# Masked cross-attention with gated feed-forward layers over sixteen two-batch tiles

A Trainium2 kernel in raw Bass, and a series of changes to it. Each change is traced through the code, then its result is given.

The kernel handles 32 batches as sixteen tiles of two and overlaps the attention of later tiles with the feed-forward part of the current tile. The tensor engine writes projections, scores and feed-forward products into the PSUM tensors `F`, `G` and `S`. The Vector and Activation engines evacuate them and do masking, softmax, normalisation and gating, Pool casts weights and computes inverse deviations, and the sync engine issues DMAs. The low halves of the weights are inspected, and a flag selects either the path with cast weights or a general path that reloads the raw weights. Ordering between engines comes from semaphores, whose per-tile wait values `at(name, tile, k)` computes as a per-tile stride times the tile index plus `k`.

## The inputs

The reference program's inputs, by name, type and shape:

~~~text
x: float32 [32, 128, 256]
ctx_2048: float32 [32, 128, 512]
mask_BxS2_fk1: float32 [32, 128]
L0_xattn_W_src: float32 [512, 512]
L0_xattn_b_src: float32 [512]
L0_xattn_W_tgt: float32 [256, 256]
L0_xattn_b_tgt: float32 [256]
L0_xattn_W_out: float32 [256, 512]
L0_xattn_b_out: float32 [256]
L0_ffn_w1_w: float32 [1024, 256]
L0_ffn_w1_s: float32 [1024]
L0_ffn_w2_w: float32 [1024, 256]
L0_ffn_w2_s: float32 [1024]
L0_ffn_h1_w: float32 [1024, 1024]
L0_ffn_h1_s: float32 [1024]
L0_ffn_h2_w: float32 [1024, 1024]
L0_ffn_h2_s: float32 [1024]
L0_ffn_w3_w: float32 [256, 1024]
L0_ffn_w3_s: float32 [256]
~~~

## The kernel

This version passes the check below. Parts that the changes do not touch are left out, as marked.

~~~python
import numpy as np
import concourse.bass as bass
from concourse import mybir
from contextlib import ExitStack
F32, F32R, I32 = mybir.dt.float32, mybir.dt.float32r, mybir.dt.int32
U16, BF16 = mybir.dt.uint16, mybir.dt.bfloat16
ALU, ACT, AX = mybir.AluOpType, mybir.ActivationFunctionType, mybir.AxisListType
P = 128
B, D, DC, HID = 32, 256, 512, 1024
HEADS, DH = 8, 32
NB = 2
T = NB * P
TILES = B // NB
KD, KC, KH = D // P, DC // P, HID // P
ROWS = P // DH
SCALE = 1.0 / float(np.sqrt(DH))
EPS = 1e-5
CH = 1024
CHUNKS = 2 * KD + 2 * KH + KH * D // CH
EARLY = 2 * KD
WARM = 10
PAD = 8
MASKED = -3.0e38
PER = dict(
# ... lines 25 to 33 left out
def program(nc, x, ctxT, mask_row, mask_col, wsT, wvT, wtT, woT, b_cols, b_v, b_out, w1T, w2T, h1T, h2T,
            w3T, s_cols, s3, out):
    st = ExitStack()
    with st:
        def sb(name, shape, dt=F32):
            return st.enter_context(nc.sbuf_tensor(name, shape, dt))
# ... lines 40 to 48 left out
        WK, WV = sb("WK", [P, KC, D]), sb("WV", [P, KC, D])
        WQ, WO = sb("WQ", [P, KD, D]), sb("WO", [P, 2 * KD, D])
# ... lines 51 to 72 left out
        p_dram = [nc.dram_tensor(f"p_dram{j}", (ROWS, P, HEADS * DH), F32, kind="Internal").ap() for j in range(NB)]
# ... lines 74 to 86 left out
        def cT_of(a):
            return cT_1 if isinstance(a, int) and a == 1 else cT[:]
        def x_of(a):
            return x_in_1 if isinstance(a, int) and a == 1 else x_in[:]
        def mrow_of(a):
            return mrow_1 if isinstance(a, int) and a == 1 else mrow[:]
        F = [st.enter_context(nc.psum_tensor(f"F{i}", [P, 2, T], F32)) for i in range(2)]
        G = [st.enter_context(nc.psum_tensor(f"G{i}", [P, 2 * T], F32)) for i in range(2)]
        S = st.enter_context(nc.psum_tensor("S", [P, ROWS, NB, KD, P], F32))
        def s_bank(r):
            return S[:, r].rearrange("p j c s -> p (j c s)")
        def f_bank(i):
            return F[i][:].rearrange("p h t -> p (h t)")
        p_banks = [[s_bank(0), s_bank(1)], [f_bank(0), f_bank(1)]]
        tail_banks = [s_bank(2), s_bank(3)]
        o_banks = [G[0][:], s_bank(0)]
        def xt_bank(a):
            return f_bank(0) if isinstance(a, int) and a == 1 else G[0][:]
        def q_bank(a):
            return f_bank(1) if isinstance(a, int) and a == 1 else G[0][:]
        def v_bank(a):
            return f_bank(0) if isinstance(a, int) and a == 0 else G[1][:]
        def gate_banks(q):
            if q % 2:
                return F[0][:], F[1][:]
            return G[0][:].rearrange("p (h t) -> p h t", h=2), G[1][:].rearrange("p (h t) -> p h t", h=2)
        def sem(name):
            return st.enter_context(nc.semaphore(name))
# ... lines 115 to 196 left out
        def at(name, tile, k):
            value = tile * PER[name] + k
            return max(value, 0) if isinstance(value, int) else value
        big = ((w1T, W1_raw, W1), (w2T, W2_raw, W2), (h1T, H1_raw, H1), (h2T, H2_raw, H2), (w3T, W3_raw, W3))
        chunks = [(src[:, k:k + CH // W.shape[2], :], raw[:, k:k + CH // W.shape[2], :], W[:, k:k + CH // W.shape[2], :])
                  for src, raw, W in big for k in range(0, W.shape[1], CH // W.shape[2])]
        assert len(chunks) == CHUNKS
        on_act = [0, 1, 2, 3, 4, 5, 8, 9, 10, 11, 12, 13, 14, 15, 16]
        on_dve = [6, 7, 17, 18, 20]
        on_pool = [19, 21]
        def wait_x(engine, a):
            if isinstance(a, int) and a == 1:
                engine.wait_ge(x_loaded_1, 16)
            else:
                engine.wait_ge(x_loaded, 16 if isinstance(a, int) and a == 0 else at("x_loaded", a - 1, 16))
        def wait_ctx(engine, a):
            if isinstance(a, int) and a == 1:
                engine.wait_ge(ctx_loaded_1, 16)
            else:
                engine.wait_ge(ctx_loaded, 16 if isinstance(a, int) and a == 0 else at("ctx_loaded", a - 1, 16))
        def wait_mrow(engine, a):
            if isinstance(a, int) and a == 1:
                engine.wait_ge(mrow_loaded_1, 16)
            else:
                engine.wait_ge(mrow_loaded, 16 if isinstance(a, int) and a == 0 else at("mrow_loaded", a - 1, 16))
        def low_halves(n):
            return chunks[n][1].bitcast(U16).rearrange("p k (m two) -> p (k m) two", two=2)[:, :, 0]
        block = st.enter_context(nc.Block())
        @block.sync
        def _(sp):
# ... lines 227 to 235 left out
            def load_mask_col(m):
                sp.wait_ge(v_ready, at("v_ready", m - 1, 2))
                sp.dma_start(mcol[:], mask_col[bass.ds(m, 1)].rearrange("o p n -> (o p) n")).then_inc(mcol_loaded, 16)
# ... lines 239 to 255 left out
            def tile(f, a, m):
                if m is not None:
                    load_ctx(m)
                    load_mask_row(m)
                if a is not None:
                    turn_p(a, 0)
                    turn_p(a, 1)
                if m is not None:
                    load_mask_col(m)
                    load_x(m)
                store(f)
# ... lines 267 to 292 left out
            load_chunks(range(EARLY + KH, CHUNKS))
            sp.dma_start(s3_bc[:], s3.broadcast_to([P, D])).then_inc(s3_loaded, 16)
            sp.wait_ge(flag_ready, 1)
            early_exact = sp.value_load(flag[0:1, 0:1], min_val=0, max_val=1)
            with sp.If(early_exact):
                sp.sem_inc(raw_loaded, 32)
            with sp.Else():
                sp.wait_ge(chunk_cast, EARLY)
                for src, raw, _ in big[:2]:
                    sp.dma_start(raw[:], src).then_inc(raw_loaded, 16)
            load_mask_col(1)
            sp.wait_ge(flag_ready, 2)
            all_exact = sp.value_load(flag[0:1, 1:2], min_val=0, max_val=1)
            with sp.If(all_exact):
                sp.sem_inc(raw_loaded, 80)
            with sp.Else():
                sp.wait_ge(chunk_cast, CHUNKS)
                sp.wait_ge(up_done, at("up_done", 0, 4))
                sp.wait_ge(raw_loaded, 32)
                for src, raw, _ in big:
                    sp.dma_start(raw[:], src).then_inc(raw_loaded, 16)
            load_mask_col(2)
            tile(0, 1, 3)
            with sp.Fori(1, TILES - 3) as i:
                tile(i, i + 1, i + 3)
            tile(TILES - 3, TILES - 2, None)
            tile(TILES - 2, TILES - 1, None)
            tile(TILES - 1, None, None)
            for j in range(NB):
                sp.wait_ge(stored[j], at("stored", TILES, 0))
        @block.tensor
        def _(pe):
            mm = nc.tensor.matmul
            def transposes_x(a):
                pe.wait_ge(xn_ready, at("xn_ready", a, 2))
                if isinstance(a, int) and a == 1:
                    pe.wait_ge(ptA_ready, 2)
                elif not isinstance(a, int) or a > 1:
                    pe.wait_ge(sil_ready, at("sil_ready", a - 2, KH - 2))
                for j in range(NB):
                    for c in range(KD):
                        ins = nc.tensor.transpose(xt_bank(a)[:, c * T + j * P:c * T + (j + 1) * P],
                                                  xn[:, j, c * P:(c + 1) * P], ident[:])
                ins.then_inc(xt_done, 1)
            def project_k(a, c):
                pe.wait_ge(wk_loaded, 16)
                wait_ctx(pe, a)
                if isinstance(a, int) and a == 1:
                    pe.wait_ge(kT_ready, at("kT_ready", 0, 2))
                elif not isinstance(a, int) or a > 1:
                    pe.wait_ge(g_ready, at("g_ready", a - 2, KH - 2))
                    if isinstance(a, int) and a == 2:
                        pe.wait_ge(vb_ready, at("vb_ready", 1, 1))
                for k in range(KC):
                    ins = mm(G[1][:, c * T:(c + 1) * T], WK[:, k, c * P:(c + 1) * P], cT_of(a)[:, k, :],
                             start=k == 0, stop=k == KC - 1)
                ins.then_inc(k_done, 1)
            def project_q(a):
                pe.wait_ge(xnT_ready, at("xnT_ready", a, 1))
                pe.wait_ge(wq_loaded, 16)
                if isinstance(a, int) and a == 1:
                    pe.wait_ge(ptV_ready, 2)
                for c in range(KD):
                    for k in range(KD):
                        ins = mm(q_bank(a)[:, c * T:(c + 1) * T], WQ[:, k, c * P:(c + 1) * P], xnT[:, k, :],
                                 start=k == 0, stop=k == KD - 1)
                ins.then_inc(q_done, 1)
            def project_v(a):
                pe.wait_ge(wv_loaded, 16)
                wait_ctx(pe, a)
                if not isinstance(a, int) or a > 0:
                    pe.wait_ge(kT_ready, at("kT_ready", a, 2))
                if isinstance(a, int) and a == 1:
                    pe.wait_ge(g_ready, at("g_ready", 0, KH - 2))
                for j in range(NB):
                    for k in range(KC):
                        ins = mm(v_bank(a)[:, j * D:(j + 1) * D], cT_of(a)[:, k, j * P:(j + 1) * P], WV[:, k, :],
                                 start=k == 0, stop=k == KC - 1)
                ins.then_inc(v_done, 1)
            def scores(a):
                pe.wait_ge(qT_ready, at("qT_ready", a, 2))
                pe.wait_ge(masked, at("masked", a - 1, 2))
                if isinstance(a, int) and a == 1:
                    pe.wait_ge(x2_ready, at("x2_ready", 0, 2))
                for c in range(KD):
                    pe.wait_ge(kT_ready, at("kT_ready", a, c + 1))
                    for j in range(NB):
                        for r in range(ROWS):
                            rows = slice(r * DH, (r + 1) * DH)
                            ins = mm(S[:, r, j, c, :], qT[rows, c, j * P:(j + 1) * P],
                                     kT[rows, c, j * P:(j + 1) * P], start=True, stop=True)
                ins.then_inc(scores_done, 1)
            def transpose_p_0(j):
                pe.wait_ge(probs_ready, at("probs_ready", 0, j + 1))
                if j == 0:
                    pe.wait_ge(masked, at("masked", 0, 2))
# ... lines 389 to 472 left out
            def gate_up(f, q, general):
                gate_bank, up_bank = gate_banks(q)
                pe.wait_ge(x2_ready, at("x2_ready", f, 2))
                if q == 1 and isinstance(f, int) and f == 0:
                    pe.wait_ge(xnT_ready, at("xnT_ready", 1, 1))
                elif q == 1:
                    pe.wait_ge(scaled[0], at("scaled", f - 1, 1))
                elif q > 1:
                    pe.wait_ge(sil_ready, at("sil_ready", f, 2 * q - 2))
                for h in range(2):
                    cols = slice((2 * q + h) * P, (2 * q + h + 1) * P)
                    ins = ffn_group(gate_bank[:, h, :], (W1, W1_raw), cols, x2h, x2l, general)
                ins.then_inc(gate_done, 1)
                if q == 0 and isinstance(f, int) and f == 0:
                    pe.wait_ge(kT_ready, at("kT_ready", 1, 2))
                elif q == 1 and isinstance(f, int) and f == 0:
                    pe.wait_ge(qT_ready, at("qT_ready", 1, 2))
                elif q == 1:
                    pe.wait_ge(scaled[1], at("scaled", f - 1, 1))
                elif q > 1:
                    pe.wait_ge(g_ready, at("g_ready", f, 2 * q - 2))
                for h in range(2):
                    cols = slice((2 * q + h) * P, (2 * q + h + 1) * P)
                    ins = ffn_group(up_bank[:, h, :], (W2, W2_raw), cols, x2h, x2l, general)
                ins.then_inc(up_done, 1)
            def middle(f, q, half, general):
                W, hi, lo = ((H1, H1_raw), hAh, hAl) if q < 8 else ((H2, H2_raw), hBh, hBl)
                if half == 0 and q in (4, 8) and isinstance(f, int) and f == 0:
                    pe.wait_ge(chunk_cast, EARLY + (q // 4) * KH)
                if half == 0 and q == 4:
                    pe.wait_ge(sil_ready, at("sil_ready", f, KH))
                elif half == 0 and q == 5:
                    pe.wait_ge(g_ready, at("g_ready", f, KH))
                elif half == 0:
                    pe.wait_ge(gelu_ready, at("gelu_ready", f, 2 * (q - 5)))
                m = 2 * (q % 4) + half
                def ready(k):
                    if m == 0 and k % 2 == 0:
                        pe.wait_ge(h_ready, at("h_ready", f, q - 4 + k // 2 + 1))
                ins = ffn_group(F[q % 2][:, half, :], W, slice(m * P, (m + 1) * P), hi, lo, general, ready)
                if half:
                    ins.then_inc(mid_done, 1)
            def ffn_out(f, general):
                if isinstance(f, int) and f == 0:
                    pe.wait_ge(chunk_cast, CHUNKS)
                for j, ks in ((0, range(6)), (1, range(6)), (0, (6, 7)), (1, (6, 7))):
                    if ks[0] == 0:
                        pe.wait_ge(gelu_ready, at("gelu_ready", f, 14 + 2 * j))
                    for k in ks:
                        if j == 0 and k % 2 == 0:
                            pe.wait_ge(h_ready, at("h_ready", f, 8 + k // 2 + 1))
                        for q, h in enumerate((hAh, hAl)):
                            first, last = k == 0 and q == 0, k == KH - 1 and q == 1
# ... lines 526 to 528 left out
                            else:
                                ins = mm(F[j][:, 0, :], lhsT, W3[:, k, :], start=first, stop=last)
                    if ks[-1] == KH - 1:
                        ins.then_inc(out_done, 1)
            def gates_part(f, a, n, general):
                first = isinstance(f, int) and f == 0
                if a is not None and not first:
                    scores(a)
                for q in range(4):
                    gate_up(f, q, general)
                    if first and q == 0:
                        scores(1)
                if first:
                    project_v(1)
                if n is not None:
                    transposes_x(n)
                    project_k(n, 0)
                    project_k(n, 1)
                    project_q(n)
                    project_v(n)
            def middle_part(f, a, general):
                for q in range(4, 12):
                    for half in range(2):
                        if a is not None and (q, half) == (8, 0):
                            attend(a)
                            out_proj(a)
                        if a is not None and (q, half) == (10, 0):
                            transpose_x2(a)
                        middle(f, q, half, general)
                ffn_out(f, general)
            def first_gates(general):
                transpose_p_0(0)
                out_proj_x_0(0)
                attend_0(0)
                out_proj_x_0(1)
                transpose_p_0(1)
                out_proj_u_0(0)
                attend_0(1)
                out_proj_u_0(1)
                transposes_x(1)
                project_k(1, 1)
                transpose_x2_0(0)
                transpose_x2_0(1)
                project_q(1)
                gates_part(0, 1, 2, general)
            def tiles(general):
                middle_part(0, 1, general)
                with pe.Fori(1, TILES - 2) as i:
                    gates_part(i, i + 1, i + 2, general)
                    middle_part(i, i + 1, general)
                gates_part(TILES - 2, TILES - 1, None, general)
                middle_part(TILES - 2, TILES - 1, general)
                gates_part(TILES - 1, None, None, general)
                middle_part(TILES - 1, None, general)
            pe.wait_ge(consts_ready, 4)
            for _ in range(WARM):
                mm(F[0][:, 0, 0:P], ident[:], ident[:], start=True, stop=True)
            transposes_x(0)
            project_q(0)
            project_k(0, 0)
            project_k(0, 1)
# ... lines 590 to 594 left out
            with pe.If(early_exact):
                pe.wait_ge(chunk_cast, EARLY)
                first_gates(False)
                pe.wait_ge(flag_ready, 2)
                all_exact = pe.value_load(flag[0:1, 1:2], min_val=0, max_val=1)
                with pe.If(all_exact):
                    tiles(False)
                with pe.Else():
                    pe.wait_ge(raw_loaded, 112)
                    tiles(True)
            with pe.Else():
                pe.wait_ge(raw_loaded, 32)
                first_gates(True)
                pe.wait_ge(raw_loaded, 112)
                tiles(True)
        @block.scalar
        def _(act):
            fn = nc.scalar.activation
            def silu(f, q):
                gate_bank, _ = gate_banks(q)
                for p in (2 * q, 2 * q + 1):
                    if not isinstance(f, int):
                        act.wait_ge(g_ready, at("g_ready", f, max(p - 3, 0)))
                    act.wait_ge(gate_done, at("gate_done", f, q + 1))
                    if isinstance(f, int) and (f or p > 3):
                        act.wait_ge(g_ready, at("g_ready", f, max(p - 3, 0)))
                    fn(sil[:, p % 4, :], gate_bank[:, p % 2, :], ACT.Silu, scale=scols[:, p:p + 1]).then_inc(sil_ready, 1)
            def gelu(f, q):
                act.wait_ge(h_ready, at("h_ready", f, q - 1))
                act.wait_ge(mid_done, at("mid_done", f, q - 3))
                for m in (0, 1):
                    col = KH + 2 * q + m
                    fn(g[:, q % 2, m, :], F[q % 2][:, m, :], ACT.Gelu,
                       scale=scols[:, col:col + 1]).then_inc(gelu_ready, 1)
            def copy_xnT(a):
                act.wait_ge(xt_done, at("xt_done", a, 1))
                act.wait_ge(q_done, at("q_done", a - 1, 1))
                act.wait_ge(xnO_ready, at("xnO_ready", a - 1, 1))
                fn(xnT[:].rearrange("p c t -> p (c t)"), xt_bank(a), ACT.Copy).then_inc(xnT_ready, 1)
# ... lines 634 to 637 left out
            def exps(a, j):
                act.wait_ge(negmax_ready, at("negmax_ready", a, j + 1))
                for r in range(ROWS):
                    for c in range(KD):
                        h = r * KD + c
                        ins = fn(pr[j][:, r, c, :], pr[j][:, r, c, :], ACT.Exp, bias=nmx[:, j, h:h + 1],
                                 scale=SCALE, accum_out=den[:, j, h:h + 1])
                ins.then_inc(exp_ready, 1)
            def scale_v(a):
                act.wait_ge(vb_ready, at("vb_ready", a, 1))
                act.wait_ge(mcol_loaded, at("mcol_loaded", a, 16))
                act.wait_ge(av_done, at("av_done", a - 1, 2))
                for j in range(NB):
                    fn(v[:, j, :], vb[:, j, :], ACT.Copy, scale=mcol[:, j:j + 1]).then_inc(v_ready, 1)
            def copy_pT_0(j):
                act.wait_ge(pt_done, 2 * j + 1)
# ... lines 654 to 665 left out
            def x2_hi(a):
                act.wait_ge(x2t_done, at("x2t_done", a, 2))
                act.wait_ge(up_done, at("up_done", a - 1, 4))
                fn(x2h[:].rearrange("p c t -> p (c t)"), G[0][:], ACT.Copy).then_inc(x2hi_ready, 2)
            def look(ns):
                for n in ns:
                    act.wait_ge(chunk_loaded[n], 16)
                    looked = on_act.index(n)
                    act.wait_ge(act_looked, max(looked - 1, 0))
                    fn(look_out[:, looked % 2, :], low_halves(n), ACT.Copy,
                       accum_out=low_bits[:, n:n + 1]).then_inc(act_looked, 1)
            def tile(f, a, n):
                first = isinstance(f, int) and f == 0
                for q in range(4):
                    silu(f, q)
                    if first:
                        look(on_act[6 + q:7 + q])
                if first:
                    look(on_act[10:12])
                if n is not None:
                    copy_xnT(n)
                if first:
                    look(on_act[12:15])
                if a is not None:
                    exps(a, 0)
                    exps(a, 1)
                if first:
                    scale_v(1)
                for q in range(4, 12):
                    gelu(f, q)
                    if a is not None and q == 7:
                        copy_upd(a)
                        if n is not None:
                            scale_v(n)
                    if n is not None and q == 8:
                        keep_xnT(n)
                    if a is not None and q == 9:
                        x2_hi(a)
            act.wait_ge(consts_ready, 2)
            fn(act_set[:], neg_half[:, 0:1], ACT.Exp).then_inc(act_set_ready, 1)
            copy_xnT(0)
# ... lines 707 to 727 left out
        def _(dve):
            V = nc.vector
            def keep_residual(f):
                dve.wait_ge(x1_ready, at("x1_ready", f, 2))
                dve.wait_ge(y_ready, at("y_ready", f - 1, 2))
                V.tensor_copy(res[:], x1[:]).then_inc(res_ready, 1)
            def ln1_stats(a):
                wait_x(dve, a)
                for j in range(NB):
                    V.bn_stats(st1[:, j, :], x_of(a)[:, j, :]).then_inc(stats1, 1)
                dve.wait_ge(stats1, at("stats1", a, 2))
                dve.sem_inc(stats_seen, 1)
                for j in range(NB):
                    V.bn_aggr(mv1[:, j, :], st1[:, j, :]).then_inc(stats1, 1)
                dve.wait_ge(stats1, at("stats1", a, 4))
                V.tensor_scalar_add(ve1[:], mv1[:, :, 1], EPS).then_inc(veps1, 1)
            def ln1_apply(a):
                dve.wait_ge(rstd1, at("rstd1", a, 1))
                dve.wait_ge(xt_done, at("xt_done", a - 1, 1))
                for j in range(NB):
                    V.tensor_scalar(xn[:, j, :], x_of(a)[:, j, :], mv1[:, j, 0:1], rs1[:, j:j + 1],
                                        ALU.subtract, ALU.mult).then_inc(xn_ready, 1)
            def mask_bias(a):
                wait_mrow(dve, a)
                V.tensor_scalar(mbias[:], mrow_of(a), 0.0, MASKED, ALU.is_equal, ALU.mult).then_inc(mask_bias_ready, 1)
            def bias_mask_k(a):
                wait_mrow(dve, a)
                dve.wait_ge(scores_done, at("scores_done", a - 1, 1))
                dve.wait_ge(k_done, at("k_done", a, 2))
                for c in range(KD):
                    V.scalar_tensor_tensor(kT[:, c, :], G[1][:, c * T:(c + 1) * T], bcols[:, c:c + 1],
                                           mrow_of(a), ALU.add, ALU.mult).then_inc(kT_ready, 1)
            def bias_mask_q(a):
                dve.wait_ge(q_done, at("q_done", a, 1))
                wait_mrow(dve, a)
                dve.wait_ge(scores_done, at("scores_done", a - 1, 1))
                for c in range(KD):
                    V.scalar_tensor_tensor(qT[:, c, :], q_bank(a)[:, c * T:(c + 1) * T], bcols[:, KD + c:KD + c + 1],
                                           mrow_of(a), ALU.add, ALU.mult).then_inc(qT_ready, 1)
            def bias_v(a):
                dve.wait_ge(v_done, at("v_done", a, 1))
                dve.wait_ge(v_ready, at("v_ready", a - 1, 2))
                dve.wait_ge(bv_loaded, 16)
                V.tensor_tensor(vb[:], G[1][:].rearrange("p (j n) -> p j n", j=NB),
                                    bv_bc[:].unsqueeze(1).broadcast_to([P, NB, D]), ALU.add).then_inc(vb_ready, 1)
            def bias_v_0():
                dve.wait_ge(v_done, at("v_done", 0, 1))
                dve.wait_ge(bv_masked, 1)
                dve.wait_ge(vb_ready, at("vb_ready", 0, 1))
                for j in range(NB):
                    V.scalar_tensor_tensor(v[:, j, :], v_bank(0)[:, j * D:(j + 1) * D], mcol[:, j:j + 1], vb[:, j, :],
                                           ALU.mult, ALU.add).then_inc(v_ready, 1)
            def mask_scores(a, j):
                dve.wait_ge(scores_done, at("scores_done", a, 1))
                dve.wait_ge(av_done, at("av_done", a - 1, 2))
                dve.wait_ge(mask_bias_ready, at("mask_bias_ready", a, 1))
                bias = mbias[:, j * P:(j + 1) * P].unsqueeze(1).unsqueeze(1).broadcast_to([P, ROWS, KD, P])
                V.tensor_tensor(pr[j][:], S[:, :, j, :, :], bias, ALU.add).then_inc(masked, 1)
            def row_max(a, j):
                dve.wait_ge(masked, at("masked", a, j + 1))
                V.tensor_reduce(mx[:, j, :], pr[j][:].rearrange("p r c s -> p (r c) s"),
                                AX.X, ALU.max).then_inc(max_ready, 1)
                dve.wait_ge(max_ready, at("max_ready", a, j + 1))
                dve.wait_ge(exp_ready, at("exp_ready", a - 1, j + 1))
                V.tensor_scalar_mul(nmx[:, j, :], mx[:, j, :], -SCALE).then_inc(negmax_ready, 1)
            def normalise(a, j):
                dve.wait_ge(exp_ready, at("exp_ready", a, j + 1))
                V.reciprocal(rden[:, j, :], den[:, j, :]).then_inc(recip, 1)
                dve.wait_ge(recip, at("recip", a, j + 1))
                p8 = pr[j][:].rearrange("p r c s -> p (r c) s")
                V.tensor_tensor(p8, p8, rden[:, j, :].unsqueeze(2).broadcast_to([P, HEADS, P]),
                                ALU.mult).then_inc(probs_ready, 1)
            def copy_pT_0(j):
                dve.wait_ge(pt_done, 2 * j + 2)
                V.tensor_copy(pr[j][:, :, 1, :], p_banks[j][1].rearrange("p (r t) -> p r t", r=ROWS)).then_inc(ptV_ready, 1)
            def turn_blocks(a, j):
                dve.wait_ge(probs_ready, at("probs_ready", a, j + 1))
                dve.wait_ge(p_written[j], at("p_written", a - 1, 0))
                V.transpose(pb[j][:].rearrange("p s (h b) -> p h s b", b=DH),
                            pr[j][:].rearrange("p r c (s b) -> p (r c) s b", b=DH)).then_inc(pb_ready, 1)
# ... lines 808 to 822 left out
            def x2_lo_0(j):
                dve.wait_ge(x2hi_ready, at("x2hi_ready", 0, j + 1))
                part = slice(j * P, (j + 1) * P)
                V.tensor_tensor(x2l[:, :, part], tail_banks[j][:, 0:KD * P].rearrange("p (c t) -> p c t", c=KD),
                                x2h[:, :, part].bitcast(F32), ALU.subtract).then_inc(x2_ready, 1)
            def residual_ln2_stats(a):
                dve.wait_ge(o_done, at("o_done", a, 2))
                dve.wait_ge(xb_ready, at("xb_ready", a, 2))
                V.tensor_tensor(x1[:], G[1][:].rearrange("p (j n) -> p j n", j=NB), xb[:], ALU.add).then_inc(x1_ready, 2)
                dve.wait_ge(x1_ready, at("x1_ready", a, 2))
                for j in range(NB):
                    V.bn_stats(st2[:, j, :], x1[:, j, :]).then_inc(stats2, 1)
                dve.wait_ge(stats2, at("stats2", a, 2))
                dve.sem_inc(stats_seen, 1)
                for j in range(NB):
                    V.bn_aggr(mv2[:, j, :], st2[:, j, :]).then_inc(stats2, 1)
                dve.wait_ge(stats2, at("stats2", a, 4))
                V.tensor_scalar_add(ve2[:], mv2[:, :, 1], EPS).then_inc(veps2, 2)
            def ln2_apply(a):
                dve.wait_ge(rstd2, at("rstd2", a, 2))
                dve.wait_ge(x2t_done, at("x2t_done", a - 1, 2))
                for j in range(NB):
                    V.tensor_scalar(xn2[:, j, :], x1[:, j, :], mv2[:, j, 0:1], rs2[:, j:j + 1],
                                        ALU.subtract, ALU.mult).then_inc(xn2_ready, 1)
            def x2_lo(a):
                dve.wait_ge(x2hi_ready, at("x2hi_ready", a, 2))
                dve.wait_ge(up_done, at("up_done", a - 1, 4))
                V.tensor_tensor(x2l[:].rearrange("p c t -> p (c t)"), G[0][:],
                                x2h[:].rearrange("p c t -> p (c t)").bitcast(F32), ALU.subtract).then_inc(x2_ready, 2)
            def gate_times_up(f, q):
                _, up_bank = gate_banks(q)
                dve.wait_ge(up_done, at("up_done", f, q + 1))
                dve.wait_ge(h_ready, at("h_ready", f, max(q - 1, 0)))
                for p in (2 * q, 2 * q + 1):
                    dve.wait_ge(sil_ready, at("sil_ready", f, p + 1))
                    V.scalar_tensor_tensor(g[:, q % 2, p % 2, :], up_bank[:, p % 2, :], scols[:, KH + p:KH + p + 1],
                                               sil[:, p % 4, :], ALU.mult, ALU.mult).then_inc(g_ready, 1)
            def split(f, q):
                hi, lo = ((hAh, hAl), (hBh, hBl), (hAh, hAl))[q // 4]
                pair = slice(2 * (q % 4), 2 * (q % 4) + 2)
                if q < 4:
                    dve.wait_ge(g_ready, at("g_ready", f, 2 * q + 2))
                    dve.wait_ge(out_done, at("out_done", f - 1, 2))
                elif q < 8:
                    dve.wait_ge(gelu_ready, at("gelu_ready", f, 2 * (q - 4) + 2))
                    dve.wait_ge(mid_done, at("mid_done", f - 1, 8))
                    if q == 4 and isinstance(f, int) and f == 0:
                        dve.wait_ge(xb_ready, at("xb_ready", 1, 2))
                else:
                    dve.wait_ge(gelu_ready, at("gelu_ready", f, 2 * (q - 4) + 2))
                    dve.wait_ge(mid_done, at("mid_done", f, 4))
                V.tensor_copy(hi[:, pair, :], g[:, q % 2, :, :]).then_inc(hi_ready, 1)
                dve.wait_ge(hi_ready, at("hi_ready", f, q + 1))
                V.tensor_tensor(lo[:, pair, :], g[:, q % 2, :, :], hi[:, pair, :].bitcast(F32),
                                ALU.subtract).then_inc(h_ready, 1)
            def scale_out(f, j):
                dve.wait_ge(out_done, at("out_done", f, j + 1))
                dve.wait_ge(stored[j], at("stored", f - 1, 16))
                V.tensor_tensor(y[:, j, :], F[j][:, 0, :], s3_bc[:], ALU.mult).then_inc(scaled[j], 1)
            def add_residual(f, j):
                dve.wait_ge(scaled[j], at("scaled", f, 1))
                V.tensor_tensor(y[:, j, :], y[:, j, :], res[:, j, :], ALU.add).then_inc(y_ready, 1)
            def look(n):
                dve.wait_ge(chunk_loaded[n], 16)
                V.tensor_reduce(low_bits[:, n:n + 1], low_halves(n), AX.X, ALU.max).then_inc(dve_looked, 1)
            def count_low_bits(i, last):
                dve.wait_ge(act_looked, sum(n < last for n in on_act))
                dve.wait_ge(dve_looked, sum(n < last for n in on_dve))
                dve.wait_ge(pool_looked, sum(n < last for n in on_pool))
                V.tensor_reduce(low_most[:, i:i + 1], low_bits[:, 0:last], AX.X, ALU.max).then_inc(counted, 1)
            def raise_flag(i):
                dve.wait_ge(low_summed, i + 1)
                V.tensor_scalar(flag[:, i:i + 1], most[:, i:i + 1], 0.0, 1.0, ALU.is_equal, ALU.mult).then_inc(flag_ready, 1)
            def tile(f, a, n, m):
                first = isinstance(f, int) and f == 0
                keep_residual(f)
                if a is not None and not first:
                    mask_scores(a, 0)
                gate_times_up(f, 0)
                if first:
                    mask_scores(1, 0)
                split(f, 0)
                if first:
                    ln1_stats(2)
                gate_times_up(f, 1)
                split(f, 1)
                gate_times_up(f, 2)
                if a is not None:
                    row_max(a, 0)
                if first:
                    ln1_apply(2)
                gate_times_up(f, 3)
                split(f, 2)
                split(f, 3)
                if first:
                    bias_v(1)
                if a is not None:
                    mask_scores(a, 1)
                if first:
                    row_max(1, 1)
                    for c in on_dve[2:]:
                        look(c)
                if n is not None:
                    bias_mask_k(n)
                if a is not None and not first:
                    row_max(a, 1)
                if first:
                    count_low_bits(1, CHUNKS)
                if n is not None:
                    mask_bias(n)
                    bias_mask_q(n)
                if first:
                    raise_flag(1)
                if a is not None:
                    normalise(a, 0)
                if n is not None:
                    bias_v(n)
                if a is not None:
                    turn_blocks(a, 0)
                    normalise(a, 1)
                    turn_blocks(a, 1)
                for q in range(4, 8):
                    split(f, q)
                if a is not None:
                    residual_ln2_stats(a)
                    ln2_apply(a)
                split(f, 8)
                split(f, 9)
                if a is not None:
                    x2_lo(a)
                split(f, 10)
                if m is not None:
                    ln1_stats(m)
                    ln1_apply(m)
                split(f, 11)
                scale_out(f, 0)
                scale_out(f, 1)
                add_residual(f, 0)
                add_residual(f, 1)
            ln1_stats(0)
            ln1_apply(0)
            mask_bias(0)
            dve.wait_ge(bias_loaded, 16)
            bias_mask_q(0)
# ... lines 967 to 981 left out
            residual_ln2_stats_0(1)
            ln2_apply_0(0)
            ln2_apply_0(1)
            x2_lo_0(0)
            x2_lo_0(1)
            bias_mask_k(1)
            look(on_dve[0])
            bias_mask_q(1)
            mask_bias(1)
            look(on_dve[1])
            dve.wait_ge(scales_loaded, 16)
            dve.wait_ge(s3_loaded, 16)
            tile(0, 1, 2, 3)
            with dve.Fori(1, TILES - 3) as i:
                tile(i, i + 1, i + 2, i + 3)
            tile(TILES - 3, TILES - 2, TILES - 1, None)
            tile(TILES - 2, TILES - 1, None, None)
            tile(TILES - 1, None, None, None)
        @block.gpsimd
        def _(pool):
            Gp = nc.gpsimd
            def inverse_std1(a):
                pool.wait_ge(veps1, at("veps1", a, 1))
                Gp.tensor_tensor(rs1[:], ve1[:], neg_half[:], ALU.pow).then_inc(rstd1, 1)
            def add_bias(a):
                wait_x(pool, a)
                pool.wait_ge(x1_ready, at("x1_ready", a - 1, 2))
                pool.wait_ge(bo_loaded, 16)
                for j in range(NB):
                    Gp.tensor_tensor(xb[:, j, :], x_of(a)[:, j, :], bo_bc[:], ALU.add).then_inc(xb_ready, 1)
            def inverse_std2(a):
                pool.wait_ge(veps2, at("veps2", a, 2))
                Gp.tensor_tensor(rs2[:], ve2[:], neg_half[:], ALU.pow).then_inc(rstd2, 2)
            def inverse_std2_0(j):
                pool.wait_ge(veps2, at("veps2", 0, j + 1))
                Gp.tensor_tensor(rs2[:, j:j + 1], ve2[:, j:j + 1], neg_half[:, 0:1], ALU.pow).then_inc(rstd2, 1)
            def sum_low_bits(i):
                pool.wait_ge(counted, i + 1)
                Gp.tensor_reduce(most[:, i:i + 1], low_most[:, i:i + 1], AX.C, ALU.max).then_inc(low_summed, 1)
            def mask_bv():
                pool.wait_ge(bv_loaded, 16)
                pool.wait_ge(mcol_loaded, 16)
                Gp.tensor_scalar(vb[:, 0, :], bv_bc[:], mcol[:, 0:1], None, ALU.mult).then_inc(bv_masked, 1)
                Gp.tensor_scalar(vb[:, 1, :], bv_bc[:], mcol[:, 1:2], None, ALU.mult).then_inc(vb_ready, 1)
            def look(n):
                pool.wait_ge(chunk_loaded[n], 16)
                Gp.tensor_reduce(low_bits[0:1, n:n + 1], low_halves(n), AX.XYZWC, ALU.max).then_inc(pool_looked, 1)
            def cast(n):
                _, raw, W = chunks[n]
                for ns, looked in ((on_act, act_looked), (on_dve, dve_looked), (on_pool, pool_looked)):
                    if n in ns:
                        pool.wait_ge(looked, ns.index(n) + 1)
                Gp.tensor_copy(W, raw).then_inc(chunk_cast, 1)
            def tile(a, n, m):
                inverse_std2(a)
                if n is not None:
                    add_bias(n)
                if m is not None:
                    inverse_std1(m)
            pool.memset(neg_half[:], -0.5).then_inc(consts_ready, 1)
            pool.memset(low_bits[:], 0.0).then_inc(consts_ready, 1)
            pool.memset(ident[:], 0.0).then_inc(consts_ready, 1)
            pool.wait_ge(consts_ready, 3)
            pool.affine_select(out=ident[:], in_=ident[:], compare_op=ALU.not_equal, fill=1.0, base=0,
                               pattern=[[-1, P]], channel_multiplier=1).then_inc(consts_ready, 1)
            inverse_std1(0)
            for n in range(EARLY):
                cast(n)
            sum_low_bits(0)
            mask_bv()
            pool.wait_ge(probs_ready, at("probs_ready", 0, 1))
            add_bias(0)
            inverse_std1(1)
            inverse_std2_0(0)
            inverse_std2_0(1)
            inverse_std1(2)
            for n in on_pool:
                look(n)
            pool.wait_ge(h_ready, at("h_ready", 0, 3))
            for n in range(EARLY, EARLY + 6):
                cast(n)
            sum_low_bits(1)
            for n in range(EARLY + 6, EARLY + KH):
                cast(n)
            add_bias(1)
            for n in range(EARLY + KH, CHUNKS):
                cast(n)
            tile(1, 2, 3)
            with pool.Fori(2, TILES - 2) as a:
                tile(a, a + 1, a + 2)
            tile(TILES - 2, TILES - 1, None)
            tile(TILES - 1, None, None)
def kernel(x, ctx_2048, mask_BxS2_fk1, L0_xattn_W_src, L0_xattn_b_src, L0_xattn_W_tgt, L0_xattn_b_tgt,
# ... lines 1075 to 1078 left out
    A = np.asarray
# ... lines 1080 to 1099 left out
    ins = [nc.dram_tensor(n, a.shape, mybir.dt.from_np(a.dtype), kind="ExternalInput").ap() for n, a in arrays.items()]
    out = nc.dram_tensor("out", (B, P, D), F32, kind="ExternalOutput").ap()
# ... lines 1102 to 1105 left out
~~~

## The check

Each version is built for the chip and then run in the instruction-level simulator with its race detector on. The run must end, and the outputs must be finite and agree with the reference within bounds. A version can fail by a data race (a PSUM bank conflict among them), a semaphore race, a deadlock, NaN or inf, wrong values, a read of memory that it has not written, or a refusal by the build. The simulator fills memory that was never written with NaN and refuses most reads of bytes that still belong to an earlier tile.

## Change 1, to the kernel above

~~~diff
--- before.py
+++ after.py
@@ -546,6 +546,7 @@
                     project_k(n, 1)
                     project_q(n)
                     project_v(n)
+                    scores(n)
             def middle_part(f, a, general):
                 for q in range(4, 12):
                     for half in range(2):
@@ -600,7 +601,7 @@
                 with pe.If(all_exact):
                     tiles(False)
                 with pe.Else():
-                    pe.wait_ge(raw_loaded, 112)
+                    pe.wait_ge(raw_loaded, 80)
                     tiles(True)
             with pe.Else():
                 pe.wait_ge(raw_loaded, 32)
~~~

The change adds `scores(n)` after `project_v(n)` in `gates_part` and lowers the `raw_loaded` wait from 112 to 80 in the branch with exact early weights only. Two things are to be checked: whether each tile's scores enter `S` and count in `scores_done` exactly once, and whether a `raw_loaded` value of 80 guarantees every raw buffer that `tiles(True)` reads.

Each call of `scores` adds one to `scores_done`. `gates_part(0, 1, 2, general)` now ends with `scores(2)`, and the first loop trip, `gates_part(i, i + 1, i + 2, general)` with `i` = 1, still opens with `scores(a)` for `a` = 2. Tile 2 is written and counted twice. On the DVE, `mask_scores(2, 0)` waits for tile 2's one increment of `scores_done`, tile 1's `av_done` and tile 2's `mask_bias_ready`, and all of these are reached during tile 0.

The DVE enters tile 1 through `keep_residual(1)`, whose `y_ready` wait reaches back to `out_done` of tile 0. The next PE work is the second `scores(2)`, which waits only for tile 2's `qT_ready` and `kT_ready` and tile 1's `masked`. It can therefore write the four banks of `S` while `mask_scores(2, 0)` reads them, a bank collision by the Trainium skill's PSUM page.

`raw_loaded` goes from 32 to 112 through five loads of 16, so 80 does not cover all five loads. That fault exists only where `all_exact` is false; the `S` conflict is met in `tiles(False)` too.

Verdict: it fails with a data race.

Result: the version failed with a data race.

~~~text
PsumBankConflict: PSUM bank conflict (core 0): DVE READ(S) and the earlier PE WRITE(S) both use PSUM bank 4, partitions 0-31, and nothing orders them: the earlier instruction is PE instruction #567 and engine DVE is only synchronized with PE instructions through #554. Two engines may not access one 2048-byte PSUM bank within the same 32-partition quadrant at the same time, reads included and whether or not their bytes overlap (here partitions 0-127 on PE and 0-127 on DVE): the bank is one single-ported RAM per partition and the hardware does not arbitrate. On trn2 the NEFF runs to completion and NRT reports TRAINIUM_NC_ERROR_TYPE_PSUM_COLLISION (NRT_EXEC_COMPLETED_WITH_ERR, code 1004), a colliding read can return corrupted data and a colliding Activation or DVE write is mostly dropped; measured for every pairing of a PE write, an Activation read or write and a DVE read or write in one block, clean across quadrants and across banks. Order the two with a semaphore wait, or put them on different banks. (neuron-cc's scheduler fences such pairs, in a pass concourse does not run; Tile serializes the accesses to each PSUM bank.)
[cut]
~~~

## Change 2, to the kernel above

~~~diff
--- before.py
+++ after.py
@@ -580,7 +580,7 @@
                 middle_part(TILES - 2, TILES - 1, general)
                 gates_part(TILES - 1, None, None, general)
                 middle_part(TILES - 1, None, general)
-            pe.wait_ge(consts_ready, 4)
+            pe.wait_ge(consts_ready, 3)
             for _ in range(WARM):
                 mm(F[0][:, 0, 0:P], ident[:], ident[:], start=True, stop=True)
             transposes_x(0)
@@ -753,8 +753,8 @@
             def bias_mask_k(a):
                 wait_mrow(dve, a)
                 dve.wait_ge(scores_done, at("scores_done", a - 1, 1))
-                dve.wait_ge(k_done, at("k_done", a, 2))
                 for c in range(KD):
+                    dve.wait_ge(k_done, at("k_done", a, c + 1))
                     V.scalar_tensor_tensor(kT[:, c, :], G[1][:, c * T:(c + 1) * T], bcols[:, c:c + 1],
                                            mrow_of(a), ALU.add, ALU.mult).then_inc(kT_ready, 1)
             def bias_mask_q(a):
@@ -772,8 +772,7 @@
                                     bv_bc[:].unsqueeze(1).broadcast_to([P, NB, D]), ALU.add).then_inc(vb_ready, 1)
             def bias_v_0():
                 dve.wait_ge(v_done, at("v_done", 0, 1))
-                dve.wait_ge(bv_masked, 1)
-                dve.wait_ge(vb_ready, at("vb_ready", 0, 1))
+                dve.wait_ge(bv_masked, 2)
                 for j in range(NB):
                     V.scalar_tensor_tensor(v[:, j, :], v_bank(0)[:, j * D:(j + 1) * D], mcol[:, j:j + 1], vb[:, j, :],
                                            ALU.mult, ALU.add).then_inc(v_ready, 1)
@@ -1021,8 +1020,8 @@
             def mask_bv():
                 pool.wait_ge(bv_loaded, 16)
                 pool.wait_ge(mcol_loaded, 16)
-                Gp.tensor_scalar(vb[:, 0, :], bv_bc[:], mcol[:, 0:1], None, ALU.mult).then_inc(bv_masked, 1)
-                Gp.tensor_scalar(vb[:, 1, :], bv_bc[:], mcol[:, 1:2], None, ALU.mult).then_inc(vb_ready, 1)
+                for j in range(NB):
+                    Gp.tensor_scalar(vb[:, j, :], bv_bc[:], mcol[:, j:j + 1], None, ALU.mult).then_inc(bv_masked, 1)
             def look(n):
                 pool.wait_ge(chunk_loaded[n], 16)
                 Gp.tensor_reduce(low_bits[0:1, n:n + 1], low_halves(n), AX.XYZWC, ALU.max).then_inc(pool_looked, 1)
@@ -1038,10 +1037,9 @@
                     add_bias(n)
                 if m is not None:
                     inverse_std1(m)
+            pool.memset(ident[:], 0.0).then_inc(consts_ready, 1)
             pool.memset(neg_half[:], -0.5).then_inc(consts_ready, 1)
-            pool.memset(low_bits[:], 0.0).then_inc(consts_ready, 1)
-            pool.memset(ident[:], 0.0).then_inc(consts_ready, 1)
-            pool.wait_ge(consts_ready, 3)
+            pool.wait_ge(consts_ready, 2)
             pool.affine_select(out=ident[:], in_=ident[:], compare_op=ALU.not_equal, fill=1.0, base=0,
                                pattern=[[-1, P]], channel_multiplier=1).then_inc(consts_ready, 1)
             inverse_std1(0)
~~~

The change drops the `low_bits` memset, reorders the Pool constants, makes `bias_mask_k` wait on `k_done` per half, and counts both `mask_bv` writes on `bv_masked`. Two things are to be checked: whether every partition of `low_bits` that `count_low_bits` reads has been written, and whether `vb_ready` still reaches the values that its later waits compute through `at`.

Pool's `look` writes `low_bits[0:1, n:n+1]`, one partition of columns 19 and 21, while `count_low_bits(1, CHUNKS)` reads 128 partitions of 22 columns. Without the memset, these looks leave partitions 1 to 127 of both columns unwritten, which is a fault.

`bias_v` adds one `vb_ready` per tile, and `mask_bv` gave tile 0's. Without it, `bias_v(1)` brings the count to 1 where `scale_v(1)` asks for 2, and `bias_v(2)` waits for `v_ready` from `scale_v(1)`. That stalls. Both faults lie in the body of `tile(0, 1, 2, 3)`.

Tile 0's K projection comes earlier. The PE issues `project_k(0, 0)` and `project_k(0, 1)` back to back, each counting `k_done` on its fourth matmul. `G[1]` is `[P, 2 * T]` fp32, 2048 bytes, one bank. The new `at("k_done", a, c + 1)` lets half 0 of `bias_mask_k(0)` read columns 0 to 255 at a count of 1, while the second projection writes columns 256 to 511. The Trainium skill's PSUM page makes disjoint columns of one bank collide, so this is met first.

Verdict: it fails with a data race.

Result: the version failed with a data race.

~~~text
PsumBankConflict: PSUM bank conflict (core 0): DVE READ(G1) and the earlier PE WRITE(G1) both use PSUM bank 3, partitions 0-31, and nothing orders them: the earlier instruction is PE instruction #26 and engine DVE is only synchronized with PE instructions through #22. Two engines may not access one 2048-byte PSUM bank within the same 32-partition quadrant at the same time, reads included and whether or not their bytes overlap (here partitions 0-127 on PE and 0-127 on DVE): the bank is one single-ported RAM per partition and the hardware does not arbitrate. On trn2 the NEFF runs to completion and NRT reports TRAINIUM_NC_ERROR_TYPE_PSUM_COLLISION (NRT_EXEC_COMPLETED_WITH_ERR, code 1004), a colliding read can return corrupted data and a colliding Activation or DVE write is mostly dropped; measured for every pairing of a PE write, an Activation read or write and a DVE read or write in one block, clean across quadrants and across banks. Order the two with a semaphore wait, or put them on different banks. (neuron-cc's scheduler fences such pairs, in a pass concourse does not run; Tile serializes the accesses to each PSUM bank.)
[cut]
~~~

## Change 3, to the kernel above

~~~diff
--- before.py
+++ after.py
@@ -605,7 +605,7 @@
             with pe.Else():
                 pe.wait_ge(raw_loaded, 32)
                 first_gates(True)
-                pe.wait_ge(raw_loaded, 112)
+                pe.wait_ge(raw_loaded, 80)
                 tiles(True)
         @block.scalar
         def _(act):
@@ -679,9 +679,7 @@
                 for q in range(4):
                     silu(f, q)
                     if first:
-                        look(on_act[6 + q:7 + q])
-                if first:
-                    look(on_act[10:12])
+                        look((on_act[6:7], on_act[7:9], on_act[9:10], on_act[10:13])[q])
                 if n is not None:
                     copy_xnT(n)
                 if first:
~~~

The change lowers the `raw_loaded` wait to 80 in the branch with inexact early weights and redistributes the Activation engine's looks in the first tile over its four `silu` steps. Two things are to be checked: whether `act_looked` counts each chunk of `on_act` exactly once, and whether a `raw_loaded` value of 80 guarantees every raw buffer that `tiles(True)` reads.

The four `silu` steps now look at `on_act[6:7]`, `on_act[7:9]`, `on_act[9:10]` and `on_act[10:13]`, indices 6 to 12. The unchanged `look(on_act[12:15])` after `copy_xnT(n)` covers 12 to 14. Index 12, chunk 14, is looked at twice.

Both looks write `look_out[:, 0, :]` and `low_bits[:, 14:15]`, and both wait for `act_looked` of 11, which indices 0 to 10 supply. `copy_xnT(2)` between them waits on PE work that needs `sil_ready` of 6, from before the first look of index 12. The second write is therefore unordered with the first. The two looks write equal values, but the extra increment does not stay harmless: `count_low_bits(1, CHUNKS)` asks for 15 and can pass before chunk 16's look has counted.

`raw_loaded` starts at 32 and gains 16 from each of five loads, so 80 does not cover all five for `tiles(True)`. Those loads wait for `chunk_cast` of 22, and `cast(16)` waits for the fifteenth `act_looked`, which follows the duplicate. The `look_out` race is met first.

Verdict: it fails with a data race.

Result: the version failed with a data race.

~~~text
RaceCondition: Single-core race (core 0)
WRITE(look_out) without proper synchronization with prior op WRITE(look_out) which is Activation instruction #48, but this WRITE is only synchronized with Activation instructions through #46.
Prior Instruction I-6205 : ACT Activation wait:S[act_looked]>=11 out=[dt.bfloat16@look_out_set:[[2048, 128], [1, 1024]], dt.float32@low_bits_set+14:[[22, 128], [1, 1]]] in=[dt.uint16@H2_raw_52_set+4096:[[16384, 128], [2, 1024]], 0, 1, 0] func=ActivationFunctionType.Copy  update:S[act_looked]++1
Current Instruction I-6212 : ACT Activation wait:S[act_looked]>=11 out=[dt.bfloat16@look_out_set:[[2048, 128], [1, 1024]], dt.float32@low_bits_set+14:[[22, 128], [1, 1]]] in=[dt.uint16@H2_raw_52_set+4096:[[16384, 128], [2, 1024]], 0, 1, 0] func=ActivationFunctionType.Copy  update:S[act_looked]++1
~~~
